# A change to a kernel

A Trainium2 kernel in raw Bass. Each change is traced through the code before it is run; then its result is given, and at the end why.

## The inputs

From the reference program:

~~~python
kernel_name = 'mk_rec_standalone_d1_rec_r8_b161b8'
~~~

The reference program's inputs, by name, type and shape:

~~~text
r_goby_idx: int32 [2048]
r_is_indel: int32 [2048]
r_matches_ref: int32 [2048]
r_from_seq: int32 [2048, 64]
r_to_seq: int32 [2048, 64]
r_count_fwd: int32 [2048]
r_count_rev: int32 [2048]
r_nwf_numbers: int32 [11, 2048, 32]
r_nwf_freqs: int32 [11, 2048, 32]
L0_rec_goby_emb: float32 [100, 4]
L0_rec_bool_emb: float32 [2, 2]
L0_rec_count_emb: float32 [12500, 5]
L0_rec_base_emb: float32 [85, 6]
L0_rec_seq_Wx: float32 [6, 256]
L0_rec_seq_Wh: float32 [64, 256]
L0_rec_seq_b: float32 [256]
L0_rec_nwf_num_emb: float32 [6, 1000, 4]
L0_rec_nwf_freq_emb: float32 [6, 1000, 4]
L0_rec_nwf_Wx: float32 [6, 8, 32]
L0_rec_nwf_Wh: float32 [6, 8, 32]
L0_rec_nwf_b: float32 [6, 32]
L0_rec_reduce_W: float32 [234, 64]
L0_rec_reduce_b: float32 [64]
~~~

## The kernel

This version passes the check below. Parts that the changes do not touch are left out, as marked.

~~~python
from contextlib import ExitStack
import numpy as np
import concourse.bass as bass
from concourse import mybir
F32 = mybir.dt.float32
BF16 = mybir.dt.bfloat16
I32 = mybir.dt.int32
I16 = mybir.dt.int16
ALU = mybir.AluOpType
ACT = mybir.ActivationFunctionType
P = 128
B = 2048
SLOTS = B // P
LANES = P
SEQ_T, NWF_T = 64, 32
SEQ_H, SEQ_E, VOCAB = 64, 6, 85
NWF_H, NWF_E, NWF_ROWS = 8, 8, 1000
FEATURES = 11
SETS = [(0, 2), (2, 2), (4, 2), (6, 2), (8, 1), (9, 2)]
NSETS = len(SETS)
OUT = 64
GATES = [(0, ACT.Sigmoid), (2, ACT.Tanh), (1, ACT.Sigmoid), (3, ACT.Sigmoid)]
CH = 512
# ... lines 24 to 29 stand in the diff
    for _ty in range(2):
        for _q in ([(0, 1), (2, 3)] if _n == 2 else [(0, 1, 2, 3)]):
            UNITS.append((_ty, _m, _q))
NU = len(UNITS)
SEQ_UNITS = [(0, 0), (0, 1), (1, 0), (1, 1)]
NS = len(SEQ_UNITS)
SEQ_UNIT_SLOTS = [CELLS.index(("seq", p, 2 * c + 1)) for p, c in SEQ_UNITS]
STORED_AS = [FEATURES * ty + 2 * m - (m == 5) + (q[0] // 2) for ty, m, q in UNITS]
SET_END = [max(u for u, x in enumerate(UNITS) if x[1] == m) for m in range(NSETS)]
SET_SLOT = [e // 2 + 1 for e in SET_END]
QUAD_AT = [64, 96, 0, 32]
RING = 4
C_ID, C_RED, C_DIAG, C_LOW, C_HIGH, C_SEQ, C_FIRST, C_ALL = 0, 128, 192, 256, 257, 258, 260, 264
class Round:
    def __init__(self, i, times, plus):
        self.i, self.times, self.plus = i, times, plus
    def count(self, each, more, per=1):
        if self.i is None:
            return (each * self.plus + more) // per
        return self.i * (self.times * each // per) + (each * self.plus + more) // per
# ... lines 50 to 55 stand in the diff
    eng.wait_ge(sem, value)
def unit_of(r, u):
    return (NU * r.plus + u) % RING
def build(nc, goby_idx, is_indel, matches_ref, from_seq, to_seq, count_fwd, count_rev, numbers, freqs,
          goby_emb, bool_emb, count_emb, base_emb, seq_Wx, seq_Wh, seq_b, num_emb, freq_emb,
          nwf_Wx, nwf_Wh, nwf_b, reduce_W, reduce_b, consts, out):
    ctx = ExitStack()
    with ctx:
        def sb(name, shape, dt, stack=ctx):
            return stack.enter_context(nc.sbuf_tensor(name, shape, dt))
        def sem(name):
            return ctx.enter_context(nc.semaphore(name))
        low_dram = nc.dram_tensor("low_digits", [NWF_T, NU, 4, CH], BF16, kind="Internal").ap()
        high_dram = nc.dram_tensor("high_digits", [NWF_T, NU, 4, CH], BF16, kind="Internal").ap()
        tok_dram = nc.dram_tensor("seq_tokens", [SEQ_T, SLOTS // 2, 2, 2, LANES], BF16, kind="Internal").ap()
# ... lines 71 to 77 stand in the diff
        seq_out_w = sb("seq_out_w", [P, 2, OUT], F32)
        nwf_w = sb("nwf_w", [P, 2, NSETS, 4, 64], F32)
        nwf_bias = sb("nwf_bias", [P, NSETS, 4], F32)
        tab = sb("tab", [P, 3, 2 * NSETS, 32], BF16)
# ... lines 82 to 92 stand in the diff
        dig = [sb(f"dig{k}", [P, nidx], BF16, prep) for k in range(2)]
        turned = [sb(f"turned{k}", [P, nidx], BF16, prep) for k in range(2)]
        ident_bf = sb("ident_bf", [P, P], BF16, prep)
        tab_f = sb("tab_f", [P, 2 * NSETS + 2, 32], F32, prep)
# ... lines 97 to 103 stand in the diff
        s_cst = sem("s_cst")
# ... lines 105 to 111 stand in the diff
        s_gather = sem("s_gather")
        s_few_idx = sem("s_few_idx")
# ... lines 114 to 117 left out
        s_stored = [sem(f"s_stored{k}") for k in range(2)]
# ... lines 119 to 121 left out
        STORES = [2] * 2 + [4] * 4
# ... lines 123 to 133 left out
        weight_dmas, table_dmas, out_dmas = [], [], []
# ... lines 135 to 142 left out
        for ty, src in enumerate((num_emb, freq_emb)):
# ... lines 144 to 148 left out
        for dst, src in ((tab_f[0:VOCAB, 2 * NSETS, 0:SEQ_E], base_emb),
                         (tab_f[VOCAB:P, 2 * NSETS, 0:SEQ_E], base_emb[0:cut, :]),
                         (tab_f[0:VOCAB - cut, 2 * NSETS + 1, 0:SEQ_E], base_emb[cut:VOCAB, :]),
                         (tab_f[VOCAB - cut:2 * VOCAB - cut, 2 * NSETS + 1, 0:SEQ_E], base_emb)):
# ... lines 153 to 162 left out
        def gather_small(pool, places):
            for n, s in places:
                table = (goby_emb, bool_emb, bool_emb, count_emb, count_emb)[n]
                at, width = ((0, 4), (4, 2), (6, 2), (8, 5), (13, 5))[n]
                nc.gpsimd.indirect_dma_start(
# ... lines 168 to 174 stand in the diff
                for n, src in enumerate((goby_idx, is_indel, matches_ref, count_fwd, count_rev)):
                    sp.dma_start(few_in[:, n, :], src.rearrange("(b s) -> b s", s=SLOTS)).then_inc(s_few, 16)
                for k, src in enumerate((from_seq, to_seq)):
                    sp.dma_start(seq_in[k], src.rearrange("(b s) t -> b (s t)", s=SLOTS)).then_inc(s_in[k], 16)
                sp.dma_start(cst[:, :], consts).then_inc(s_cst, 16)
                for k, src in enumerate((numbers, freqs)):
                    sp.dma_start(nwf_in[k].rearrange("p (j c) -> p j c", j=FEATURES),
                                 src.rearrange("j (b s) t -> b j (s t)", s=SLOTS)).then_inc(s_in[2 + k], 16)
                sp.wait_ge(s_zero, 1)
                for dst, src in table_dmas:
                    sp.dma_start(dst, src).then_inc(s_tables, 16)
                for dst, src in weight_dmas:
                    sp.dma_start(dst, src).then_inc(s_weights, 16)
# ... lines 188 to 193 stand in the diff
                for n, (k, kind) in enumerate(PASSES):
                    half = turned[n % 2]
                    if n >= 2:
                        act.wait_ge(s_stored[n % 2], 16 * stores_before(n))
                    for grp in range(GROUPS[n]):
                        at = groups_before[n] + grp
                        act.wait_ge(s_turned, at + 1)
                        nc.scalar.copy(turned_at(n, grp), tp[at % 4][:, :, :]).then_inc(s_evicted, 1)
                    act.wait_ge(s_evicted, groups_before[n + 1])
                    if kind != "seq":
                        dram = low_dram if kind == "low" else high_dram
                        for r in range(4):
                            act.dma_start(dram[:, FEATURES * (k - 2):FEATURES * (k - 1), r, :],
                                          half[32 * r:32 * r + 32, :].rearrange("p (u c) -> p u c", c=CH)
                                          ).then_inc(s_stored[n % 2], 16)
                    else:
                        for odd in range(2):
# ... lines 211 to 216 stand in the diff
            def _(pool):
                nc.gpsimd.memset(small_rows[:, :, :], 0.0).then_inc(s_small_set, 1)
                pool.wait_ge(s_small_set, 1)
# ... lines 220 to 226 stand in the diff
                gather_small(pool, SMALL[:EARLY])
            @block.vector
            def _(dve):
                chain = [0]
                def link(ins):
                    chain[0] += 1
                    ins.then_inc(s_chain, 1)
                    dve.wait_ge(s_chain, chain[0])
# ... lines 235 to 240 left out
                dve.wait_ge(s_few, 16 * 5)
# ... lines 242 to 249 stand in the diff
                    w = SLOTS * SEQ_T if k < 2 else nidx
# ... lines 251 to 260 left out
                        digit = wrap
# ... lines 262 to 267 stand in the diff
                for part in range(3):
# ... lines 269 to 273 left out
                for n in range(2):
                    one, other = tab_p[:, n, 2 * NSETS + n, :], tab_p[:, n + 1, 2 * NSETS + n, :]
                    link(nc.vector.tensor_scalar(base_p[:, n, :], one, cst[:, C_FIRST + 2 * n:C_FIRST + 2 * n + 1],
# ... lines 277 to 293 stand in the diff
                    pe.wait_ge(s_digits, n + 1)
                    for grp in range(GROUPS[n]):
                        at = groups_before[n] + grp
                        if at >= 4:
                            pe.wait_ge(s_evicted, at - 3)
                        for q in range(4):
                            block_at = (4 * grp + q) * P
# ... lines 301 to 332 stand in the diff
        gate_done = sem("gate_done")
        ig_ready = sem("ig_ready")
        c_scaled = sem("c_scaled")
        c_ready = sem("c_ready")
# ... lines 337 to 352 stand in the diff
        def cell_sets(c):
            return [m for m, (f, n) in enumerate(SETS) if NWF_CELLS[c][0] <= f * LANES < sum(NWF_CELLS[c])]
        def previous_seq(k):
            _, p, c = CELLS[k]
# ... lines 357 to 370 stand in the diff
                at_least(sp, onehot_ready, units(r, 2 * k + 1, -RING))
                sp.dma_start(low[:, at:at + 2, :],
                             low_dram[bass.ds(step, 1), both, :, :].rearrange("t u r c -> t u (r c)")
                             .to_broadcast([P, 2, 4 * CH])).then_inc(low_here[pair], 16)
                at_least(sp, kept_ready, units(r, 2 * k + 1, -RING))
                for g in range(4):
                    sp.dma_start(high[32 * g:32 * g + 32, at:at + 2, :],
                                 high_dram[bass.ds(step, 1), both, g, :]
                                 .to_broadcast([32, 2, CH])).then_inc(high_here[pair], 16)
# ... lines 380 to 398 left out
        def new_h_low(pool, r, k, slot2):
            _, n = cell_cols(CELLS[k])
            at_least(pool, tanh_ready, cell_number(r, k))
            nc.gpsimd.tensor_tensor(new_h(k, r)[0], gates[3][slot2][0:64, 0:n], tanh_c[0:64, slot2, 0:n],
                                    ALU.mult).then_inc(h_low, 1)
        def new_h_high(dve, r, k, slot2):
            _, n = cell_cols(CELLS[k])
            at_least(dve, tanh_ready, cell_number(r, k))
            nc.vector.tensor_tensor(new_h(k, r)[1], gates[3][slot2][64:128, 0:n], tanh_c[64:128, slot2, 0:n],
                                    ALU.mult).then_inc(h_high, 1)
        def c_of(k):
# ... lines 410 to 461 stand in the diff
            nc.scalar.activation(tanh_c[:, slot2, 0:n], c, ACT.Tanh).then_inc(tanh_ready, 1)
        def store_x(act, r, m):
            f, count = SETS[m]
            at, n = f * LANES, count * LANES
            at_least(act, kept_used, units(r, SET_END[m]))
# ... lines 467 to 482 stand in the diff
                            for m in cell_sets(c):
                                a, w = SETS[m][0] * LANES - at, SETS[m][1] * LANES
# ... lines 485 to 512 stand in the diff
                        at_least(pe, h_low, cell_number(prev, slot))
                        at_least(pe, h_high, cell_number(prev, slot))
                        at_least(pe, seq_x_done, seqs(before(r), SEQ_UNITS.index((par, c // 2))))
                    else:
# ... lines 517 to 524 stand in the diff
                                                        seq_hx[par][z][:, at:at + n], start=True, stop=True)
                        else:
                            for m in cell_sets(c):
                                a, w = SETS[m][0] * LANES, SETS[m][1] * LANES
                                for z in range(2):
                                    last = nc.tensor.matmul(g_ps[g][64 * z:64 * z + 64, a - at:a - at + w],
                                                            nwf_w[:, z, m, place, :],
# ... lines 532 to 552 stand in the diff
                        at_least(pe, onehot_ready, units(r, u))
                        at_least(pe, kept_ready, units(r, u, -2))
                        for part in range(3):
                            for g in range(4):
                                last = nc.tensor.matmul(e_ps[u % 2][32 * g:32 * g + 32, :], tab[:, part, 2 * m + ty, :],
# ... lines 558 to 560 left out
        def bring(pe, r, u):
# ... lines 562 to 566 left out
            for i, q in enumerate(quads):
                last = nc.tensor.matmul(x_ps[QUAD_AT[q]:QUAD_AT[q] + 32, 0:n],
# ... lines 569 to 688 stand in the diff
    p = np.arange(P)
# ... lines 690 to 694 left out
    part = (VOCAB, P - VOCAB, 2 * VOCAB - P)
    c[:, C_SEQ] = np.where(p < part[0], p, p - part[0])
    c[:, C_SEQ + 1] = np.where(p < part[2], p + part[1], np.where(p < part[2] + VOCAB, p - part[2], -1))
    for n, rows in enumerate((part[0], part[2])):
# ... lines 699 to 723 left out
~~~

## The check

Each version is built for the chip and then run in the instruction-level simulator with its race detector on. The run must end, and the outputs must be finite and agree with the reference within bounds. A version can fail by a data race, a semaphore race, a deadlock, NaN or inf, wrong values, a read of memory that it has not written, or a refusal by the build. The simulator fills memory that was never written with NaN and refuses most reads of bytes that still belong to an earlier tile.

## Change 1, to the kernel above

~~~diff
--- before.py
+++ after.py
@@ -24,6 +24,8 @@
 CELLS = [("seq", 0, 0), ("seq", 0, 1), ("seq", 0, 2), ("nwf", None, 0), ("seq", 0, 3), ("seq", 1, 0),
          ("seq", 1, 1), ("nwf", None, 1), ("seq", 1, 2), ("seq", 1, 3), ("nwf", None, 2)]
 NC = len(CELLS)
+SEQ_SLOTS = [k for k, x in enumerate(CELLS) if x[0] == "seq"]
+NWF_SLOTS = [k for k, x in enumerate(CELLS) if x[0] == "nwf"]
 NWF_CELLS = [(0, 512), (512, 512), (1024, 384)]
 UNITS = []
 for _m, (_f, _n) in enumerate(SETS):
@@ -50,6 +52,19 @@
     @property
     def parity(self):
         return self.plus % 2
+    @property
+    def slots(self):
+        if self.i is None and self.plus == 0:
+            return SEQ_SLOTS
+        if self.i is None and self.plus == NWF_T:
+            return NWF_SLOTS
+        return list(range(NC))
+    @property
+    def lookups(self):
+        return self.i is not None or self.plus < NWF_T
+    @property
+    def seq_lookups(self):
+        return self.i is not None or self.plus < SEQ_T // 2 - 1
 def at_least(eng, sem, value):
     if isinstance(value, int) and value <= 0:
         return
@@ -71,7 +86,8 @@
         cst = sb("cst", [P, C_ALL], F32)
         seq_hx = [[sb(f"seq_hx{p}{z}", [P, B], F32) for z in range(2)] for p in range(2)]
         seq_c = sb("seq_c", [P, B], F32)
-        nwf_hx = [[sb(f"nwf_hx{p}{z}", [P, FEATURES * LANES], F32) for z in range(2)] for p in range(2)]
+        nwf_hx_all = sb("nwf_hx", [P, 2, 2, FEATURES * LANES], F32)
+        nwf_hx = [[nwf_hx_all[:, p, z, :] for z in range(2)] for p in range(2)]
         nwf_c = sb("nwf_c", [P, FEATURES * LANES], F32)
         seq_w = sb("seq_w", [P, 2, 4, SEQ_H], F32)
         nwf_out_w = sb("nwf_out_w", [P, FEATURES, 8, OUT], F32)
@@ -82,11 +98,56 @@
         seq_tab = sb("seq_tab", [P, 2, 32], BF16)
         small_rows = sb("small_rows", [P, SLOTS, 32], F32)
         few_idx = sb("few_idx", [P, 5, SLOTS], I32)
+        nwf_rows = sb("nwf_rows", [P, NSETS * 4, 8], F32)
+        tok = sb("tok", [P, 2, 4 * CH], BF16)
+        seq_onehot = sb("seq_onehot", [P, 2, 4 * CH], BF16)
+        small = sb("small", [P, 4 * LANES], F32)
+        y = sb("y", [P, SLOTS, OUT], F32)
+        sx_ps = ctx.enter_context(nc.psum_tensor("sx_ps", [P, CH], F32))
+        tokens_here = [sem(f"tokens_here{n}") for n in range(2)]
+        seq_onehot_ready = sem("seq_onehot_ready")
+        seq_onehot_used = sem("seq_onehot_used")
+        seq_x_done = sem("seq_x_done")
+        def seqs(r, q, more=0):
+            return r.count(NS, q + 1 + more + NS)
+        def load_tokens(sp, r, q, seq_step):
+            par, c = SEQ_UNITS[q]
+            at_least(sp, seq_onehot_ready, 2 * seqs(r, q, -2))
+            sp.dma_start(tok[:, q % 2, :],
+                         tok_dram[bass.ds(seq_step + par, 1), 4 * c:4 * c + 4, :, :, :]
+                         .rearrange("t h z o l -> t (h z o l)")
+                         .to_broadcast([P, 4 * CH])).then_inc(tokens_here[q % 2], 16)
+        def seq_compare(dve, r, q):
+            at_least(dve, tokens_here[q % 2], r.count(16 * NS, 16 * (q - q % 2 + 2 + NS), 2))
+            for n in range(2):
+                at_least(dve, seq_onehot_used, 2 * seqs(r, q, -1) + n - 1)
+                nc.vector.tensor_scalar(seq_onehot[:, n, :], tok[:, q % 2, :],
+                                        cst[:, C_SEQ + n:C_SEQ + n + 1], None,
+                                        ALU.is_equal).then_inc(seq_onehot_ready, 1)
+        def seq_products(pe, r, q):
+            at_least(pe, seq_x_done, seqs(r, q, -1))
+            for part in range(2):
+                at_least(pe, seq_onehot_ready, 2 * seqs(r, q, -1) + part + 1)
+                view = seq_onehot[:, part, :].rearrange("p (c h z l) -> p c h z l", c=2, h=2, z=2)
+                for z, row in ((0, 64), (1, 0)):
+                    for i in range(2):
+                        last = nc.tensor.matmul(sx_ps[row + 32 * i:row + 32 * i + 32, :], seq_tab[:, part, :],
+                                                view[:, i, :, z, :], start=(part == 0), stop=(part == 1))
+                last.then_inc(seq_onehot_used, 1)
+        def store_seq_x(act, r, q):
+            par, pair = SEQ_UNITS[q]
+            at_least(act, seq_onehot_used, 2 * seqs(r, q))
+            for z, row in ((0, 64), (1, 0)):
+                for i in range(2):
+                    at = (2 * pair + i) * CH
+                    last = nc.scalar.copy(seq_hx[par][z][row:row + 32, at:at + CH],
+                                          sx_ps[row + 32 * i:row + 32 * i + 32, :])
+            last.then_inc(seq_x_done, 1)
         small_w = sb("small_w", [P, 4, OUT], F32)
         prep = ExitStack()
         nidx = FEATURES * SLOTS * NWF_T
         nwf_in = [nwf_out_w[:, :, :, :].rearrange("p j s o -> p (j s o)").bitcast(I32),
-                  sb("nwf_in1", [P, nidx], I32, prep)[:, :]]
+                  nwf_hx_all[:, :, :, :].rearrange("p a z c -> p (a z c)").bitcast(I32)]
         seq_in = [seq_c[:, k * SLOTS * SEQ_T:(k + 1) * SLOTS * SEQ_T].bitcast(I32) for k in range(2)]
         near = sb("near", [P, nidx], I16, prep)
         wrap = sb("wrap", [P, nidx], I16, prep)
@@ -97,7 +158,6 @@
         tab_r = sb("tab_r", [P, 2 * NSETS + 2, 32], F32, prep)
         tab_p = sb("tab_p", [P, 3, 2 * NSETS + 2, 32], BF16, prep)
         base_p = sb("base_p", [P, 2, 32], F32, prep)
-        nwf_rows = sb("nwf_rows", [P, NSETS * 4, 8], F32, prep)
         few_in = sb("few_in", [P, 5, SLOTS], I32, prep)
         few_f = sb("few_f", [P, 5, SLOTS], F32, prep)
         tp = [prep.enter_context(nc.psum_tensor(f"tp{n}", [P, 4, LANES], BF16)) for n in range(4)]
@@ -105,7 +165,8 @@
         s_few = sem("s_few")
         s_in = [sem(f"s_in{k}") for k in range(4)]
         s_zero = sem("s_zero")
-        s_base = sem("s_base")
+        s_state = sem("s_state")
+        s_seq_tab = sem("s_seq_tab")
         s_weights = sem("s_weights")
         s_tables = sem("s_tables")
         s_out_w = sem("s_out_w")
@@ -168,7 +229,8 @@
                     out=small_rows[:, s, at:at + width], out_offset=None, in_=table,
                     in_offset=bass.IndirectOffsetOnAxis(ap=few_idx[:, n, s:s + 1], axis=0)).then_inc(s_gather, 16)
         SMALL = [(n, s) for n in range(5) for s in range(SLOTS)]
-        EARLY = 60
+        EARLY = 40
+        LATE = 4
         with nc.Block() as block:
             @block.sync
             def _(sp):
@@ -188,6 +250,10 @@
                 for s in range(SLOTS):
                     sp.dma_start(nwf_bias[8 * s:8 * s + 8, :, :], nwf_b.rearrange("m (g u) -> u m g", g=4),
                                  allow_slow_non_contiguous=True).then_inc(s_weights, 16)
+                for k in range(2):
+                    sp.wait_ge(s_stored[k], 16 * STORES[k])
+                for q in range(NS):
+                    load_tokens(sp, Round(None, 0, -1), q, 0)
                 sp.wait_ge(s_weights, 16 * (len(weight_dmas) + SLOTS))
             @block.scalar
             def _(act):
@@ -211,6 +277,9 @@
                             act.dma_start(tok_dram[:, :, k, odd, :],
                                           half[64 * odd:64 * odd + 64, 0:8 * LANES]
                                           .rearrange("p (h l) -> p h l", h=8)).then_inc(s_stored[n % 2], 16)
+                act.wait_ge(s_state, 1)
+                for q in range(NS):
+                    store_seq_x(act, Round(None, 0, -1), q)
                 for k in range(2):
                     act.wait_ge(s_stored[k], 16 * stores_before(len(PASSES) + k))
             @block.gpsimd
@@ -220,7 +289,8 @@
                 nc.gpsimd.memset(small_rows[:, :, 18:19], 1.0).then_inc(s_small_set, 1)
                 for p in range(2):
                     for z in range(2):
-                        nc.gpsimd.memset(seq_hx[p][z][:, :], 0.0)
+                        last = nc.gpsimd.memset(seq_hx[p][z][:, :], 0.0)
+                last.then_inc(s_state, 1)
                 nc.gpsimd.memset(nwf_c[:, :], 0.0)
                 pool.wait_ge(s_small_set, 2)
                 pool.wait_ge(s_few_idx, 1)
@@ -242,8 +312,6 @@
                 for n, rows in enumerate((100, 2, 2, 12500, 12500)):
                     in_range(few_f[:, n, :], few_idx[:, n, :], few_in[:, n, :], rows)
                 nc.vector.tensor_copy(few_idx[:, :, :], few_f[:, :, :]).then_inc(s_few_idx, 1)
-                for z in range(2):
-                    nc.vector.memset(nwf_hx[0][z][:, :], 0.0)
                 dve.wait_ge(s_cst, 16)
                 link(nc.vector.tensor_copy(ident_bf[:, :], cst[:, C_ID:C_ID + P]))
                 for n, (k, kind) in enumerate(PASSES):
@@ -262,6 +330,8 @@
                     nc.vector.tensor_copy(dig[n % 2][:, 0:w], digit[:, 0:w]).then_inc(s_digits, 1)
                     dve.wait_ge(s_digits, n + 1)
                 nc.vector.memset(seq_c[:, :], 0.0)
+                for z in range(2):
+                    nc.vector.memset(nwf_hx[0][z][:, :], 0.0)
                 dve.wait_ge(s_tables, 16 * len(table_dmas))
                 link(nc.vector.memset(tab_f[:, 2 * NSETS:, SEQ_E:SEQ_E + 1], 1.0))
                 left, rest = tab_f, tab_r
@@ -277,17 +347,10 @@
                                                  None, ALU.mult))
                     nc.vector.scalar_tensor_tensor(out=seq_tab[:, n, :], in0=other,
                                                    scalar=cst[:, C_FIRST + 2 * n + 1:C_FIRST + 2 * n + 2],
-                                                   in1=base_p[:, n, :], op0=ALU.mult, op1=ALU.add)
-                dve.wait_ge(s_weights, 16 * (len(weight_dmas) + SLOTS))
-                for z in range(2):
-                    for part in range(2):
-                        src = slice(64 * part, 64 * part + 64)
-                        row = 64 * (part ^ z)
-                        link(nc.vector.tensor_tensor(
-                            nwf_w[row:row + 64, z, :, :, :].rearrange("p m g (s u) -> p (m g) s u", u=8),
-                            nwf_rows[src, :, None, :].to_broadcast([64, NSETS * 4, 8, 8]),
-                            cst[src, None, C_DIAG:C_DIAG + 64].rearrange("p o (s u) -> p o s u", u=8)
-                            .to_broadcast([64, NSETS * 4, 8, 8]), ALU.mult))
+                                                   in1=base_p[:, n, :], op0=ALU.mult,
+                                                   op1=ALU.add).then_inc(s_seq_tab, 1)
+                for q in range(NS):
+                    seq_compare(dve, Round(None, 0, -1), q)
             @block.tensor
             def _(pe):
                 for n in range(len(PASSES)):
@@ -301,32 +364,28 @@
                             last = nc.tensor.transpose(tp[at % 4][:, q, :], dig[n % 2][:, block_at:block_at + P],
                                                        ident_bf[:, :])
                         last.then_inc(s_turned, 1)
+                pe.wait_ge(s_seq_tab, 2)
+                for q in range(NS):
+                    seq_products(pe, Round(None, 0, -1), q)
         prep.close()
         work = ExitStack()
         low = sb("low", [P, RING, 4 * CH], BF16, work)
         high = sb("high", [P, RING, CH], BF16, work)
         onehot = sb("onehot", [P, RING, 4 * CH], BF16, work)
         kept = sb("kept", [P, RING, CH], F32, work)
-        tok = sb("tok", [P, 2, 4 * CH], BF16, work)
-        seq_onehot = sb("seq_onehot", [P, 2, 4 * CH], BF16, work)
         gates = [[sb(f"gate{g}{p}", [P, CH], F32, work) for p in range(2)] for g in range(4)]
         ig = sb("ig", [P, 2, CH], F32, work)
         tanh_c = sb("tanh_c", [P, 2, CH], F32, work)
         g_ps = [work.enter_context(nc.psum_tensor(f"g_ps{g}", [P, CH], F32)) for g in range(4)]
         e_ps = [work.enter_context(nc.psum_tensor(f"e_ps{n}", [P, CH], F32)) for n in range(2)]
         x_ps = work.enter_context(nc.psum_tensor("x_ps", [P, CH], F32))
-        sx_ps = work.enter_context(nc.psum_tensor("sx_ps", [P, CH], F32))
         low_here = [sem(f"low_here{n}") for n in range(2)]
         high_here = [sem(f"high_here{n}") for n in range(2)]
-        tokens_here = [sem(f"tokens_here{n}") for n in range(2)]
         onehot_ready = sem("onehot_ready")
-        seq_onehot_ready = sem("seq_onehot_ready")
         looked_up = sem("looked_up")
         kept_ready = sem("kept_ready")
         kept_used = sem("kept_used")
         nwf_x_done = sem("nwf_x_done")
-        seq_onehot_used = sem("seq_onehot_used")
-        seq_x_done = sem("seq_x_done")
         out_zero = sem("out_zero")
         x_cleared = sem("x_cleared")
         gate_ready = sem("gate_ready")
@@ -337,16 +396,29 @@
         tanh_ready = sem("tanh_ready")
         h_low = sem("h_low")
         h_high = sem("h_high")
-        def cell_number(r, k, more=0):
-            return r.count(NC, k + more + 1 - NC)
+        nwf_w_ready = sem("nwf_w_ready")
+        small_turned = sem("small_turned")
+        small_ready = sem("small_ready")
+        y_summed = sem("y_summed")
+        y_ready = sem("y_ready")
+        y_stored = sem("y_stored")
+        def cell_number(r, k, more=0, each=1, plus=0):
+            if r.i is not None:
+                return r.count(each * NC, each * (k + 1 - len(NWF_SLOTS) + more) + plus)
+            if k not in r.slots:
+                return 0
+            earlier = NC * r.plus - len(NWF_SLOTS) if r.plus else 0
+            return each * (earlier + r.slots.index(k) + 1 + more) + plus
+        def gate_number(r, k, g):
+            return cell_number(r, k, -1, 4, g + 1)
         def units(r, u, more=0):
             return r.count(NU, u + 1 + more)
         def sets(r, m, more=0):
             return r.count(NSETS, m + 1 + more)
-        def seqs(r, q, more=0):
-            return r.count(NS, q + 1 + more)
         def before(r):
             return Round(r.i, r.times, r.plus - 1)
+        def has_before(r):
+            return r.i is not None or r.plus > 0
         def cell_cols(cell):
             kind, _, c = cell
             return (c * CH, CH) if kind == "seq" else NWF_CELLS[c]
@@ -357,14 +429,12 @@
             return (1 - p, next(n for n, x in enumerate(CELLS) if x == ("seq", 1 - p, c)))
         def round_sync(sp, r, step, seq_step):
             for k in range(NC):
-                if k in SEQ_UNIT_SLOTS:
-                    q = SEQ_UNIT_SLOTS.index(k)
-                    par, c = SEQ_UNITS[q]
-                    at_least(sp, seq_onehot_ready, 2 * seqs(r, q, -2))
-                    sp.dma_start(tok[:, q % 2, :],
-                                 tok_dram[bass.ds(seq_step + par, 1), 4 * c:4 * c + 4, :, :, :]
-                                 .rearrange("t h z o l -> t (h z o l)")
-                                 .to_broadcast([P, 4 * CH])).then_inc(tokens_here[q % 2], 16)
+                if k in SEQ_UNIT_SLOTS and r.seq_lookups:
+                    load_tokens(sp, r, SEQ_UNIT_SLOTS.index(k), seq_step)
+                if r.i is None and r.plus == NWF_T - 2:
+                    sp.wait_ge(out_zero, 2 + FEATURES)
+                    for dst, src in out_dmas[k::NC]:
+                        sp.dma_start(dst, src).then_inc(s_out_w, 16)
                 at, pair = unit_of(r, 2 * k), pair_slot(r, k)
                 one, other = STORED_AS[2 * k], STORED_AS[2 * k + 1]
                 both = slice(one, other + 1, other - one)
@@ -410,52 +480,55 @@
             at, n = cell_cols(CELLS[k])
             return (seq_c if CELLS[k][0] == "seq" else nwf_c)[:, at:at + n], n
         def parity2(r, k):
-            return (NC * (r.plus - 1) + k) % 2
+            return (NC * r.plus - len(NWF_SLOTS) + k) % 2 if r.i is not None else (cell_number(r, k) - 1) % 2
         def cell_before(r, k):
-            return (r, k - 1) if k else (before(r), NC - 1)
-        def round_vector(dve, r, cells, lookups, first):
+            n = r.slots.index(k)
+            if not n and r.i is None and r.plus == 0:
+                return None
+            prev, slot = (r, r.slots[n - 1]) if n else (before(r), before(r).slots[-1])
+            return prev, slot, parity2(prev, slot)
+        def round_vector(dve, r):
             for k in range(NC):
-                if k in SEQ_UNIT_SLOTS and lookups:
-                    q = SEQ_UNIT_SLOTS.index(k)
-                    at_least(dve, tokens_here[q % 2], r.count(16 * NS, 16 * (q - q % 2 + 2), 2))
-                    for n in range(2):
-                        at_least(dve, seq_onehot_used, 2 * seqs(r, q, -1) + n - 1)
-                        nc.vector.tensor_scalar(seq_onehot[:, n, :], tok[:, q % 2, :],
-                                                cst[:, C_SEQ + n:C_SEQ + n + 1], None,
-                                                ALU.is_equal).then_inc(seq_onehot_ready, 1)
-                if k > 0 and lookups:
+                if k in SEQ_UNIT_SLOTS and r.seq_lookups:
+                    seq_compare(dve, r, SEQ_UNIT_SLOTS.index(k))
+                if k > 0 and r.lookups:
                     keep_wanted(dve, r, 2 * k - 2)
                     keep_wanted(dve, r, 2 * k - 1)
-                if k == 0 and cells:
+                if k == 0 and has_before(r):
                     keep_wanted(dve, before(r), NU - 2)
                     keep_wanted(dve, before(r), NU - 1)
-                if lookups:
+                if r.lookups:
                     for u in (2 * k, 2 * k + 1):
                         at = unit_of(r, u)
                         at_least(dve, low_here[at // 2], pair_fills(r, k, 16))
                         at_least(dve, looked_up, units(r, u, -RING))
                         nc.vector.tensor_scalar(onehot[:, at, :], low[:, at, :], cst[:, C_LOW:C_LOW + 1], None,
                                                 ALU.is_equal).then_inc(onehot_ready, 1)
-                if cells:
+                if k in r.slots:
                     two = parity2(r, k)
                     c, n = c_of(k)
-                    at_least(dve, gate_done, r.count(4 * NC, 4 * (k - NC) + 3))
+                    at_least(dve, gate_done, gate_number(r, k, 2))
                     nc.vector.tensor_tensor(c, c, gates[2][two][:, 0:n], ALU.mult).then_inc(c_scaled, 1)
-                    if not (first and k == 0):
-                        new_h_high(dve, *cell_before(r, k), 1 - two)
+                    if cell_before(r, k):
+                        new_h_high(dve, *cell_before(r, k))
                     at_least(dve, c_scaled, cell_number(r, k))
                     at_least(dve, ig_ready, cell_number(r, k))
                     nc.vector.tensor_tensor(c, c, ig[:, two, 0:n], ALU.add).then_inc(c_ready, 1)
-        def round_gpsimd(pool, r, first):
+        def round_gpsimd(pool, r):
             for k in range(NC):
-                two = parity2(r, k)
-                _, n = cell_cols(CELLS[k])
-                at_least(pool, gate_done, r.count(4 * NC, 4 * (k - NC) + 2))
-                at_least(pool, c_ready, cell_number(r, k, -2))
-                nc.gpsimd.tensor_tensor(ig[:, two, 0:n], gates[0][two][:, 0:n], gates[1][two][:, 0:n],
-                                        ALU.mult).then_inc(ig_ready, 1)
-                if not (first and k == 0):
-                    new_h_low(pool, *cell_before(r, k), 1 - two)
+                if k in r.slots:
+                    two = parity2(r, k)
+                    _, n = cell_cols(CELLS[k])
+                    at_least(pool, gate_done, gate_number(r, k, 1))
+                    at_least(pool, c_ready, cell_number(r, k, -2))
+                    nc.gpsimd.tensor_tensor(ig[:, two, 0:n], gates[0][two][:, 0:n], gates[1][two][:, 0:n],
+                                            ALU.mult).then_inc(ig_ready, 1)
+                    if cell_before(r, k):
+                        new_h_low(pool, *cell_before(r, k))
+                if r.i is None and r.plus == 0:
+                    gather_small(pool, SMALL[EARLY + LATE * k:EARLY + LATE * (k + 1)])
+                if r.i is None and r.plus == 1:
+                    nc.gpsimd.memset(nwf_out_w[:, k, :, :], 0.0).then_inc(out_zero, 1)
         def tanh_of(act, r, k, slot2):
             c, n = c_of(k)
             at_least(act, c_ready, cell_number(r, k))
@@ -467,16 +540,16 @@
             hx = nwf_hx[r.parity]
             nc.scalar.copy(hx[0][64:128, at:at + n], x_ps[64:128, 0:n])
             nc.scalar.copy(hx[1][0:64, at:at + n], x_ps[0:64, 0:n]).then_inc(nwf_x_done, 1)
-        def round_scalar(act, r, cells, lookups, first):
+        def round_scalar(act, r):
             for k in range(NC):
                 kind, par, c = CELLS[k]
-                if cells:
+                if k in r.slots:
                     two = parity2(r, k)
                     at_least(act, h_low, cell_number(r, k, -2))
                     at_least(act, h_high, cell_number(r, k, -2))
                     at, n = cell_cols(CELLS[k])
                     for g, (place, func) in enumerate(GATES):
-                        at_least(act, gate_ready, r.count(4 * NC, 4 * (k - NC) + g + 1))
+                        at_least(act, gate_ready, gate_number(r, k, g))
                         if kind == "seq":
                             last = nc.scalar.activation(gates[g][two][:, :], g_ps[g][:, :], func)
                         else:
@@ -485,28 +558,20 @@
                                 last = nc.scalar.activation(gates[g][two][:, a:a + w], g_ps[g][:, a:a + w], func,
                                                             bias=nwf_bias[:, m, place:place + 1])
                         last.then_inc(gate_done, 1)
-                    if not (first and k == 0):
-                        tanh_of(act, *cell_before(r, k), 1 - two)
-                if k in SEQ_UNIT_SLOTS and lookups:
-                    q = SEQ_UNIT_SLOTS.index(k)
-                    upar, pair = SEQ_UNITS[q]
-                    at_least(act, seq_onehot_used, 2 * seqs(r, q))
-                    for z, row in ((0, 64), (1, 0)):
-                        for i in range(2):
-                            at = (2 * pair + i) * CH
-                            last = nc.scalar.copy(seq_hx[upar][z][row:row + 32, at:at + CH],
-                                                  sx_ps[row + 32 * i:row + 32 * i + 32, :])
-                    last.then_inc(seq_x_done, 1)
+                    if cell_before(r, k):
+                        tanh_of(act, *cell_before(r, k))
+                if k in SEQ_UNIT_SLOTS and r.seq_lookups:
+                    store_seq_x(act, r, SEQ_UNIT_SLOTS.index(k))
                 for m in range(NSETS):
-                    if lookups and SET_SLOT[m] == k:
+                    if r.lookups and SET_SLOT[m] == k:
                         store_x(act, r, m)
-                    if cells and SET_SLOT[m] - NC == k:
+                    if has_before(r) and SET_SLOT[m] - NC == k:
                         store_x(act, before(r), m)
-        def round_tensor(pe, r, cells, lookups):
+        def round_tensor(pe, r):
             for k in range(NC):
                 kind, par, c = CELLS[k]
                 at, n = cell_cols(CELLS[k])
-                if cells:
+                if k in r.slots:
                     if kind == "seq":
                         back, slot = previous_seq(k)
                         prev = before(r) if back else r
@@ -517,8 +582,10 @@
                         at_least(pe, h_low, cell_number(before(r), k))
                         at_least(pe, h_high, cell_number(before(r), k))
                         at_least(pe, nwf_x_done, sets(before(r), cell_sets(c)[-1]))
+                        if r.i is None and r.plus == 1 and c == 0:
+                            pe.wait_ge(nwf_w_ready, 1)
                     for g, (place, _) in enumerate(GATES):
-                        at_least(pe, gate_done, r.count(4 * NC, 4 * (k - 1 - NC) + g + 1))
+                        at_least(pe, gate_done, cell_number(r, k, -2, 4, g + 1))
                         if kind == "seq":
                             for z in range(2):
                                 last = nc.tensor.matmul(g_ps[g][64 * z:64 * z + 64, :], seq_w[:, z, place, :],
@@ -532,21 +599,12 @@
                                                             nwf_hx[1 - r.parity][z][:, a:a + w],
                                                             start=True, stop=True)
                         last.then_inc(gate_ready, 1)
-                if k in SEQ_UNIT_SLOTS and lookups:
-                    q = SEQ_UNIT_SLOTS.index(k)
-                    at_least(pe, seq_x_done, seqs(r, q, -1))
-                    for part in range(2):
-                        at_least(pe, seq_onehot_ready, 2 * seqs(r, q, -1) + part + 1)
-                        view = seq_onehot[:, part, :].rearrange("p (c h z l) -> p c h z l", c=2, h=2, z=2)
-                        for z, row in ((0, 64), (1, 0)):
-                            for i in range(2):
-                                last = nc.tensor.matmul(sx_ps[row + 32 * i:row + 32 * i + 32, :], seq_tab[:, part, :],
-                                                        view[:, i, :, z, :], start=(part == 0), stop=(part == 1))
-                        last.then_inc(seq_onehot_used, 1)
-                for prev, u in ([(r, 2 * k - 2), (r, 2 * k - 1)] if k and lookups else
-                                [(before(r), NU - 2), (before(r), NU - 1)] if not k and cells else []):
+                if k in SEQ_UNIT_SLOTS and r.seq_lookups:
+                    seq_products(pe, r, SEQ_UNIT_SLOTS.index(k))
+                for prev, u in ([(r, 2 * k - 2), (r, 2 * k - 1)] if k and r.lookups else
+                                [(before(r), NU - 2), (before(r), NU - 1)] if not k and has_before(r) else []):
                     bring(pe, prev, u)
-                if lookups:
+                if r.lookups:
                     for u in (2 * k, 2 * k + 1):
                         ty, m, _ = UNITS[u]
                         slot = unit_of(r, u)
@@ -569,120 +627,122 @@
                                         cst[:, C_RED + 32 * ty:C_RED + 32 * ty + 32],
                                         kept[:, unit_of(r, u), i * n:(i + 1) * n], start=(ty == 0), stop=(ty == 1))
             last.then_inc(kept_used, 1)
-        PAIRS = (NWF_T - 2) // 2
+        def dense(pe):
+            y_ps = [e_ps[z][:, :].rearrange("b (s o) -> b s o", s=8) for z in range(2)]
+            pe.wait_ge(small_ready, 1)
+            pe.wait_ge(s_out_w, 16 * len(out_dmas))
+            final = Round(None, 0, SEQ_T // 2 - 1)
+            for done in (h_low, h_high):
+                pe.wait_ge(done, cell_number(final, SEQ_SLOTS[-1]))
+            for s in range(SLOTS):
+                rows = slice(s * LANES, (s + 1) * LANES)
+                into = y_ps[s // 8][:, s % 8, :]
+                nc.tensor.matmul(into, small[:, (s // 4) * LANES:(s // 4 + 1) * LANES], small_w[:, s % 4, :],
+                                 start=(s % 8 == 0), stop=False, skip_group_check=True)
+                for half in range(2):
+                    nc.tensor.matmul(into, seq_hx[0][half][:, rows], seq_out_w[:, half, :],
+                                     start=False, stop=False, skip_group_check=True)
+            pe.wait_ge(x_cleared, 1)
+            for c, (at, n) in enumerate(NWF_CELLS):
+                for done in (h_low, h_high):
+                    pe.wait_ge(done, cell_number(Round(None, 0, NWF_T), NWF_SLOTS[c]))
+                for z in range(2):
+                    for j in range(at // LANES, (at + n) // LANES):
+                        last = nc.tensor.matmul(e_ps[z][:, :], nwf_hx[0][z][:, j * LANES:(j + 1) * LANES],
+                                                nwf_out_w[:, j, :, :].rearrange("p s o -> p (s o)"),
+                                                start=False, stop=(j == FEATURES - 1), skip_group_check=True)
+                    if c == len(NWF_CELLS) - 1:
+                        last.then_inc(y_summed, 1)
+        PAIRS = (NWF_T - 4) // 2
+        HEAD = [Round(None, 0, n) for n in range(2)]
+        TAIL = [Round(None, 0, n) for n in range(NWF_T - 2, NWF_T + 1)]
         with nc.Block() as block:
             @block.sync
             def _(sp):
-                round_sync(sp, Round(None, 0, 0), 0, 0)
-                sp.wait_ge(out_zero, 1)
-                for dst, src in out_dmas:
-                    sp.dma_start(dst, src).then_inc(s_out_w, 16)
-                round_sync(sp, Round(None, 0, 1), 1, 2)
+                for r in HEAD:
+                    round_sync(sp, r, r.plus, 2 * r.plus + 2)
                 with sp.Fori(0, PAIRS) as i:
-                    for h in range(2):
-                        round_sync(sp, Round(i, 2, 2 + h), i * 2 + (2 + h), i * 4 + (4 + 2 * h))
-                sp.wait_ge(s_out_w, 16 * len(out_dmas))
+                    for h in range(2, 4):
+                        round_sync(sp, Round(i, 2, h), i * 2 + h, i * 4 + (2 * h + 2))
+                for r in TAIL[:-1]:
+                    round_sync(sp, r, r.plus, 2 * r.plus + 2)
+                for z in range(2):
+                    sp.wait_ge(y_ready, z + 1)
+                    sp.dma_start(out.rearrange("(b s) o -> b s o", s=SLOTS)[:, 8 * z:8 * z + 8, :],
+                                 y[:, 8 * z:8 * z + 8, :]).then_inc(y_stored, 16)
+                sp.wait_ge(y_stored, 32)
             @block.vector
             def _(dve):
-                round_vector(dve, Round(None, 0, 0), False, True, False)
-                round_vector(dve, Round(None, 0, 1), True, True, True)
+                for z in range(2):
+                    for part in range(2):
+                        src = slice(64 * part, 64 * part + 64)
+                        row = 64 * (part ^ z)
+                        last = nc.vector.tensor_tensor(
+                            nwf_w[row:row + 64, z, :, :, :].rearrange("p m g (s u) -> p (m g) s u", u=8),
+                            nwf_rows[src, :, None, :].to_broadcast([64, NSETS * 4, 8, 8]),
+                            cst[src, None, C_DIAG:C_DIAG + 64].rearrange("p o (s u) -> p o s u", u=8)
+                            .to_broadcast([64, NSETS * 4, 8, 8]), ALU.mult)
+                last.then_inc(nwf_w_ready, 1)
+                for r in HEAD:
+                    round_vector(dve, r)
                 with dve.Fori(0, PAIRS) as i:
-                    for h in range(2):
-                        round_vector(dve, Round(i, 2, 2 + h), True, True, False)
-                last = Round(None, 0, NWF_T)
-                round_vector(dve, last, True, False, False)
-                new_h_high(dve, last, NC - 1, parity2(last, NC - 1))
+                    for h in range(2, 4):
+                        round_vector(dve, Round(i, 2, h))
+                for r in TAIL:
+                    round_vector(dve, r)
+                new_h_high(dve, TAIL[-1], NC - 1, parity2(TAIL[-1], NC - 1))
+                for z in range(2):
+                    dve.wait_ge(y_summed, z + 1)
+                    nc.vector.tensor_scalar(y[:, 8 * z:8 * z + 8, :].rearrange("b s o -> b (s o)"), e_ps[z][:, :],
+                                            0.0, None, ALU.max).then_inc(y_ready, 1)
             @block.gpsimd
             def _(pool):
-                nc.gpsimd.memset(small_w[:, :, :], 0.0)
-                nc.gpsimd.memset(seq_out_w[:, :, :], 0.0)
-                nc.gpsimd.memset(nwf_out_w[:, :, :, :], 0.0).then_inc(out_zero, 1)
-                gather_small(pool, SMALL[EARLY:])
-                round_gpsimd(pool, Round(None, 0, 1), True)
+                nc.gpsimd.memset(small_w[:, :, :], 0.0).then_inc(out_zero, 1)
+                nc.gpsimd.memset(seq_out_w[:, :, :], 0.0).then_inc(out_zero, 1)
+                for r in HEAD:
+                    round_gpsimd(pool, r)
                 with pool.Fori(0, PAIRS) as i:
-                    for h in range(2):
-                        round_gpsimd(pool, Round(i, 2, 2 + h), False)
-                last = Round(None, 0, NWF_T)
-                pool.wait_ge(h_high, cell_number(before(last), NC - 1))
+                    for h in range(2, 4):
+                        round_gpsimd(pool, Round(i, 2, h))
+                for r in TAIL[:-1]:
+                    round_gpsimd(pool, r)
+                pool.wait_ge(h_high, cell_number(TAIL[-2], NWF_SLOTS[-1]))
                 nc.gpsimd.memset(nwf_hx[0][1][0:64, :], 0.0)
                 nc.gpsimd.memset(nwf_hx[0][0][64:128, :], 0.0).then_inc(x_cleared, 1)
                 pool.wait_ge(x_cleared, 1)
-                round_gpsimd(pool, last, False)
-                new_h_low(pool, last, NC - 1, parity2(last, NC - 1))
+                round_gpsimd(pool, TAIL[-1])
+                new_h_low(pool, TAIL[-1], NC - 1, parity2(TAIL[-1], NC - 1))
             @block.scalar
             def _(act):
-                round_scalar(act, Round(None, 0, 0), False, True, False)
-                round_scalar(act, Round(None, 0, 1), True, True, True)
+                for r in HEAD:
+                    round_scalar(act, r)
                 with act.Fori(0, PAIRS) as i:
-                    for h in range(2):
-                        round_scalar(act, Round(i, 2, 2 + h), True, True, False)
-                last = Round(None, 0, NWF_T)
-                round_scalar(act, last, True, False, False)
-                tanh_of(act, last, NC - 1, parity2(last, NC - 1))
+                    for h in range(2, 4):
+                        round_scalar(act, Round(i, 2, h))
+                for r in TAIL[:-1]:
+                    round_scalar(act, r)
+                act.wait_ge(small_turned, 1)
+                nc.scalar.copy(small[:, :], sx_ps[:, :]).then_inc(small_ready, 1)
+                round_scalar(act, TAIL[-1])
+                tanh_of(act, TAIL[-1], NC - 1, parity2(TAIL[-1], NC - 1))
             @block.tensor
             def _(pe):
-                round_tensor(pe, Round(None, 0, 0), False, True)
-                round_tensor(pe, Round(None, 0, 1), True, True)
+                for r in HEAD:
+                    round_tensor(pe, r)
                 with pe.Fori(0, PAIRS) as i:
-                    for h in range(2):
-                        round_tensor(pe, Round(i, 2, 2 + h), True, True)
-                round_tensor(pe, Round(None, 0, NWF_T), True, False)
-        work.close()
-        end = ExitStack()
-        small = sb("small", [P, 4 * LANES], F32, end)
-        y = sb("y", [P, SLOTS, OUT], F32, end)
-        y_ps = [end.enter_context(nc.psum_tensor(f"y_ps{z}", [P, 8, OUT], F32)) for z in range(2)]
-        small_ps = end.enter_context(nc.psum_tensor("small_ps", [P, 4 * LANES], F32))
-        s_small_t = sem("s_small_t")
-        s_small = sem("s_small")
-        s_sum = sem("s_sum")
-        s_y = sem("s_y")
-        s_store = sem("s_store")
-        with nc.Block() as block:
-            @block.scalar
-            def _(act):
-                act.wait_ge(s_small_t, 1)
-                nc.scalar.copy(small[:, :], small_ps[:, :]).then_inc(s_small, 1)
-            @block.vector
-            def _(dve):
-                for z in range(2):
-                    dve.wait_ge(s_sum, z + 1)
-                    nc.vector.tensor_scalar(y[:, 8 * z:8 * z + 8, :], y_ps[z][:, :, :], 0.0, None,
-                                            ALU.max).then_inc(s_y, 1)
-            @block.sync
-            def _(sp):
-                for z in range(2):
-                    sp.wait_ge(s_y, z + 1)
-                    sp.dma_start(out.rearrange("(b s) o -> b s o", s=SLOTS)[:, 8 * z:8 * z + 8, :],
-                                 y[:, 8 * z:8 * z + 8, :]).then_inc(s_store, 16)
-                sp.wait_ge(s_store, 32)
-            @block.tensor
-            def _(pe):
+                    for h in range(2, 4):
+                        round_tensor(pe, Round(i, 2, h))
+                for r in TAIL[:-1]:
+                    round_tensor(pe, r)
                 pe.wait_ge(s_gather, 16 * len(SMALL))
                 rows = small_rows[:, :, :].rearrange("b s d -> b (s d)")
                 for q in range(4):
-                    last = nc.tensor.transpose(small_ps[:, q * LANES:(q + 1) * LANES], rows[:, q * P:(q + 1) * P],
+                    last = nc.tensor.transpose(sx_ps[:, q * LANES:(q + 1) * LANES], rows[:, q * P:(q + 1) * P],
                                                cst[:, C_ID:C_ID + P])
-                last.then_inc(s_small_t, 1)
-                for z in range(2):
-                    for j in range(FEATURES):
-                        nc.tensor.matmul(y_ps[z][:, :, :].rearrange("b s o -> b (s o)"),
-                                         nwf_hx[0][z][:, j * LANES:(j + 1) * LANES],
-                                         nwf_out_w[:, j, :, :].rearrange("p s o -> p (s o)"),
-                                         start=(j == 0), stop=False, skip_group_check=True)
-                    if z == 0:
-                        pe.wait_ge(s_small, 1)
-                    for s in range(8 * z, 8 * z + 8):
-                        for half in range(2):
-                            nc.tensor.matmul(y_ps[z][:, s % 8, :],
-                                             seq_hx[0][half][:, s * LANES:(s + 1) * LANES], seq_out_w[:, half, :],
-                                             start=False, stop=False, skip_group_check=True)
-                        last = nc.tensor.matmul(y_ps[z][:, s % 8, :],
-                                                small[:, (s // 4) * LANES:(s // 4 + 1) * LANES],
-                                                small_w[:, s % 4, :],
-                                                start=False, stop=(s % 8 == 7), skip_group_check=True)
-                    last.then_inc(s_sum, 1)
-        end.close()
+                last.then_inc(small_turned, 1)
+                round_tensor(pe, TAIL[-1])
+                dense(pe)
+        work.close()
 def constants():
     c = np.zeros((P, C_ALL), np.float32)
     c[:, C_ID:C_ID + P] = np.eye(P, dtype=np.float32)
~~~

### Trace

1. The diff, in order.
- `SEQ_SLOTS`/`NWF_SLOTS`, `slots`, `lookups`, `seq_lookups`: which cells and lookups each round holds.
- `nwf_hx_all`: one tensor replaces four, and `nwf_in[1]` aliases it.
- `nwf_rows`, `tok`, `seq_onehot`, `small`, `y`, `sx_ps` become persistent; the token helpers move up.
- `s_base` becomes `s_state`; `s_seq_tab` is added.
- `EARLY` goes 60→40, with `LATE` gathers in round 0.
- The prep block gains four token units; the `nwf_hx[0]` memset moves after the passes; building `nwf_w` moves to block two.
- `cell_number`, `gate_number`, `parity2`, `cell_before` are rewritten.
- Seq cells run one round earlier; PAIRS is 14, with HEAD 0,1 and TAIL 30,31,32.
- `nwf_out_w` is cleared in round 1 and its DMAs are issued in round 30.
- The end block is folded into `dense` on `e_ps` and `sx_ps`.

2. Space. New persistent bytes per partition: `tok` 8192, `seq_onehot` 8192, `small` 2048, `y` 4096, `nwf_rows` 768, in all 23296. Prep loses `nwf_in1` 22528 and `nwf_rows` 768, also 23296.
Persistent total: cst 1056, seq_hx 32768, seq_c 8192, nwf_hx 22528, nwf_c 5632, seq_w 2048, nwf_out_w 22528, seq_out_w 512, nwf_w 12288, nwf_bias 96, tab 2304, seq_tab 128, small_rows 2048, few_idx 320, small_w 1024, plus the 23296: 136768. Prep adds 75008, giving 211776 against about 212992. The work phase adds 69632, giving 206400. PSUM: four g, two e, x and sx make eight banks; prep has sx plus the four `tp` tensors. Both fit.

3. Does the alias lose `nwf_in[1]`? It holds 11·16·32 = 5632 words and `nwf_hx_all` holds 2·2·1408 = 5632. The old early memset of `nwf_hx[0]` would have clobbered it, but it now stands after the loop whose body ends `dve.wait_ge(s_digits, n + 1)`. `nwf_hx[1]` is not cleared, yet its x rows come from `store_x` and its h rows from round 1 before round 2 reads it. Closed.

4. Prep tokens. With plus −1, `seqs` is −4+q+1+4 = q+1. Loads wait `2*seqs(r,q,-2)`: nothing for q=0,1, then 2 and 4. `tokens_here` waits are 8·(q−q%2+2): 16, 16, 32, 32. Compare q=1, n=0 waits `seq_onehot_used` 1, which the first product part gives.
Can SP read `tok_dram` too soon? It waits `s_stored[k]` for `16*STORES[k]` = 32, the two stores of pass k; pass k+2 stores follow the scalar wait at the same total, so no later increment can fill in. `s_seq_tab` 2 covers both halves of `seq_tab`. `s_state` sits on the last of four Pool memsets; the Trainium skill's GPSIMD page says each core starts the next instruction only after its share of this one, and completion needs all eight cores, so the last one covers the others. No cycle: ACT reaches the stores after all passes, and SP has already issued tables and weights.

5. Token steps. Round −1 loads steps 0,1; round r loads 2r+2. In the loop i=0, h=2 gives 6 and i=13, h=3 gives 60, which is round 29. Round 30 loads 62,63 and `seq_lookups` stops there. In bounds.

6. Numbers. Round 0 has eight cells numbered 1..8; round 1 k=0 is 11−3+1 = 9; round 2 in the loop gives 22+1−3 = 20, after round 1's 19. Round 31 ends at 349, and round 32 gives 350..352. `cell_number` of round −1 is −14+slot+1, at most −4 for slot 9, so `at_least` returns; nwf slots of round 0 give 0.
Parity: (0,9) is index 7, parity 1; (1,0) gives 0; (31,10) gives 348, even; (32,3) gives 349, odd. It alternates. `gate_done` on PE is 4(N−2)+g+1, the previous cell's gate g.

7. Does a skipped slot starve someone in round 0? Cell k=9 waits for h of k=4, produced while k=5 is handled. (1,0) needs h of (0,5), produced at k=6. `seq_x_done` for round 0 is q+1, met in prep. Overwriting x rows at slots 1,4,6,9 follows ACT's gate waits on the same cells' matmuls. Fine.

8. Tail deadlock. Pool waits `h_high` 349 before clearing x rows. DVE makes that at (32,3), after three gates of (32,3); PE needs only h of (31,3), x of round 31 and earlier gates; ACT needs h of N−2 = 348, produced in round 31. `tanh_of` (31,10) follows the gates. Then Pool proceeds with `ig`. ACT stops at `small_turned` first, which PE gives after round 31 once `s_gather` reaches 1280: 40 early, 4 per slot for k=0..9, and the k=10 slice empty, making 80. No cycle.

9. `sx_ps` reuse: PE in round 31 waits `seq_x_done` for all four units of round 30, so ACT's reads are over before the transposes. `nwf_w_ready` is waited at round 1, c=0, the first nwf cell; its inputs are covered by SP's `s_weights` wait before the block ends. The four products write disjoint pieces, so dropping `link` costs no order there.

10. `out_zero` reaches 2+11 = 13, and slots 0..10 clear all of `nwf_out_w`; round 30's DMAs wait for 13, and `dense` waits `s_out_w`. Whether left-out lines still use `s_base` cannot be seen; no printed line does.

11. `dense` on `e_ps`. The last readers are `keep_wanted` of units 20 and 21; `bring` in round 32 consumes their `kept` (its wait lines are left out). The `start` at s=0 covers 64 columns only. Do slots 1..7 add onto lookup leftovers? The Trainium skill's PSUM page says a `first_mm` matmul clears the bits of the whole 2 KiB bank in the quadrants it writes, and M=128 spans all four; so slots 1..7 overwrite first and then add. By the time the 512-column nwf products arrive, all bits are set and they accumulate. j runs 0–3, 4–7, 8–10. `y_summed` rises once per z, and DVE reads bank z only after its last product. x rows are zero by `x_cleared`, and h waits are 350..352.

12. Forecast: no fault was followed to an end. The riskiest new access is the packed accumulation in `e_ps`, closed by `start=(s % 8 == 0)` clearing the bank; next is the `nwf_in[1]` alias, closed by the moved memset. A pass is expected, with residual doubt over unprinted lines.

Verdict before the run: it passes the check (chance of passing: 80 in 100).

### Result

The version passed the check.

## Why change 1 passed

A near version failed with a data race:

~~~text
RaceCondition: Serialization hazard (Pool instruction with Q7 core 0 writing SBUF partitions 64-79 then Pool instruction with Q7 core 4 writing SBUF partitions 64-79): the earlier instruction is Pool instruction #804 and engine Pool is only synchronized with Pool instructions through #802 when the current instruction issues; two Q7 cores both reading, or both writing, the same 16 SBUF partitions at the same time can corrupt data and hang the Pool engine (seen on trn2 hardware). Make the Pool engine wait for the earlier instruction's completion before it issues the current one.
Earlier instruction:
[cut]
~~~

From that version to this one:

~~~diff
--- before.py
+++ after.py
@@ -432,4 +432,8 @@
                 if k in SEQ_UNIT_SLOTS and r.seq_lookups:
                     load_tokens(sp, r, SEQ_UNIT_SLOTS.index(k), seq_step)
+                if r.i is None and r.plus == NWF_T - 2:
+                    sp.wait_ge(out_zero, 2 + FEATURES)
+                    for dst, src in out_dmas[k::NC]:
+                        sp.dma_start(dst, src).then_inc(s_out_w, 16)
                 at, pair = unit_of(r, 2 * k), pair_slot(r, k)
                 one, other = STORED_AS[2 * k], STORED_AS[2 * k + 1]
@@ -635,5 +639,5 @@
                 into = y_ps[s // 8][:, s % 8, :]
                 nc.tensor.matmul(into, small[:, (s // 4) * LANES:(s // 4 + 1) * LANES], small_w[:, s % 4, :],
-                                 start=True, stop=False, skip_group_check=True)
+                                 start=(s % 8 == 0), stop=False, skip_group_check=True)
                 for half in range(2):
                     nc.tensor.matmul(into, seq_hx[0][half][:, rows], seq_out_w[:, half, :],
@@ -658,7 +662,4 @@
                 for r in HEAD:
                     round_sync(sp, r, r.plus, 2 * r.plus + 2)
-                sp.wait_ge(out_zero, 2 + FEATURES)
-                for dst, src in out_dmas:
-                    sp.dma_start(dst, src).then_inc(s_out_w, 16)
                 with sp.Fori(0, PAIRS) as i:
                     for h in range(2, 4):
@@ -709,4 +710,5 @@
                 nc.gpsimd.memset(nwf_hx[0][1][0:64, :], 0.0)
                 nc.gpsimd.memset(nwf_hx[0][0][64:128, :], 0.0).then_inc(x_cleared, 1)
+                pool.wait_ge(x_cleared, 1)
                 round_gpsimd(pool, TAIL[-1])
                 new_h_low(pool, TAIL[-1], NC - 1, parity2(TAIL[-1], NC - 1))
~~~

The riskiest spot is the end of the Pool stream. After `pool.wait_ge(h_high, cell_number(TAIL[-2], NWF_SLOTS[-1]))` two memsets clear 64-partition slices. The second, `nwf_hx[0][0][64:128, :]`, starts at partition 64, so its Q7 core 0 writes partitions 64-79. Next comes `round_gpsimd(pool, TAIL[-1])`, whose first compute instruction is the `ig` product of slot 3. It starts at partition 0, so its core 4 writes partitions 64-79. The bytes differ but the 16 partitions are the same.

The near version lacked `pool.wait_ge(x_cleared, 1)` between the two, and its message names exactly that shape: "Q7 core 0 writing SBUF partitions 64-79" then core 4. Instruction #804 is likely the second memset and the later one likely the `ig` product; the message is cut before it prints either instruction. The product's own waits, `gate_done` and `c_ready`, come from ACT and DVE and do not depend on the memset.

The deciding rule is the message's: two cores may not both write the same 16 partitions at once. The GPSIMD page adds that consecutive Pool instructions are no barrier between cores. Here `x_cleared` rises when the second memset completes, so the wait closes the pair. The line already stood in the kernel, and the change keeps it while rewriting the calls around it.

The trace in hindsight. The forecast was right, but no step examined the Pool pair that the near version failed on. Step 8 passes over it with "Then Pool proceeds with `ig`", and step 11 uses `x_cleared` just for zeroed x rows. Step 11 soundly closes the `e_ps` accumulation with the bank-wide clear of the bits.

Step 8 is false in "PE needs only h of (31,3), x of round 31 and earlier gates": before that cell PE also waits `s_gather` for 1280 and calls `bring` for units 20 and 21 at slot 0. No deadlock follows.

Steps 4, 9, 10 and 11 lean partly on left-out lines: `stores_before`, `weight_dmas`, any remaining `s_base`, and the waits in `bring`. The pass settles those doubts for the simulator; chip behaviour is not run.

To carry over. When a change rewrites the Pool code around compute instructions that start at different partitions, map each one's Q7 cores from its own start and check for a wait on the earlier one's completion wherever two cores meet on the same 16 partitions, even in different buffers.
